# A change to a kernel

A Trainium2 kernel in Tile for eight cores. Each change is traced through the code before it is run; then its result is given, and at the end why.

## The inputs

From the reference program:

~~~python
kernel_name = 'mk_adj_preln_d2_adj_256_422be1'
~~~

The reference program's inputs, by name, type and shape, before any split over the cores:

~~~text
x: bfloat16 [64, 256, 256]
adj: bfloat16 [64, 256, 256]
L0_gnn_W: bfloat16 [256, 256]
L0_gnn_b: bfloat16 [256]
L1_gnn_w_se: bfloat16 [3, 256]
L1_gnn_b_se: bfloat16 [3]
L1_gnn_conv1_w: bfloat16 [256, 256, 1]
L1_gnn_bn1_g: bfloat16 [256]
L1_gnn_bn1_b: bfloat16 [256]
L1_gnn_bn1_m: bfloat16 [256]
L1_gnn_bn1_v: bfloat16 [256]
L1_gnn_conv2_w: bfloat16 [256, 256, 17]
L1_gnn_bn2_g: bfloat16 [256]
L1_gnn_bn2_b: bfloat16 [256]
L1_gnn_bn2_m: bfloat16 [256]
L1_gnn_bn2_v: bfloat16 [256]
L1_gnn_w_msg: bfloat16 [256, 256]
L1_gnn_b_msg: bfloat16 [256]
L1_gnn_w_ih: bfloat16 [768, 512]
L1_gnn_b_ih: bfloat16 [768]
L1_gnn_w_hh: bfloat16 [768, 256]
L1_gnn_b_hh: bfloat16 [768]
~~~

## The kernel

This version passes the check below.

~~~python
from contextlib import ExitStack
import concourse.bass as bass
import concourse.tile as tile
from concourse import mybir
BF = mybir.dt.bfloat16
F32 = mybir.dt.float32
ACTF = mybir.ActivationFunctionType
ALU = mybir.AluOpType
AX = mybir.AxisListType
EPS = 1e-5
C8 = ("core_a", "core_b", "hbm")
NB = 8
def input_shard_spec():
    return {
        "x": (C8, None, None),
        "adj": (C8, None, None),
        "L1_gnn_conv2_w": ("core_a", "core_b", None),
        "L1_gnn_w_ih": ("hbm", ("core_a", "core_b")),
    }
def kernel(tc, ins, outs):
    nc = tc.nc
    out = outs[0]
    x_d, adj_d = ins["x"], ins["adj"]
    groups = [list(range(8))]
    gp = nc.gpsimd
    half = nc.scalar.partition_id() % 2
    vq = nc.vector.partition_id()
    vhalf = vq % 2
    vquad = vq // 4
    with ExitStack() as ctx:
        cst = ctx.enter_context(tc.tile_pool(name="cst", bufs=1))
        wk = ctx.enter_context(tc.tile_pool(name="wk", bufs=2))
        su_ctx = ctx.enter_context(ExitStack())
        ps = ctx.enter_context(tc.tile_pool(name="ps", bufs=8, space=bass.MemoryType.PSUM))
        def bank(dt=F32):
            n = 512 if dt == F32 else 1024
            return ps.tile([128, n], dt, name="bk", tag="bk")
        su = su_ctx.enter_context(tc.tile_pool(name="su", bufs=1))
        CW = 128 * 17
        c2nat = su.tile([128, CW], BF, name="c2nat")
        x = cst.tile([128, NB, 2, 256], BF, name="x")
        adj = cst.tile([128, NB, 2, 256], BF, name="adj")
        wnat = su.tile([128, 3, 2, 256], BF, name="wnat")
        bnall = cst.tile([128, 2, 2], BF, name="bnall")
        brow = cst.tile([128, 515], BF, name="brow")
        ihnat = su.tile([128, 3, 128], BF, name="ihnat")
        hhnat = su.tile([128, 6, 256], BF, name="hhnat")
        vrow = su.tile([64, 128], BF, name="vrow")
        def load_adj(eng, p):
            sl = slice(2 * p, 2 * p + 2)
            eng.dma_start(out=adj[:, sl].rearrange("p b t m -> p b (t m)"), in_=adj_d[sl].rearrange("b (p t) m -> p b (t m)", p=128))
        def load_x(eng, p):
            sl = slice(2 * p, 2 * p + 2)
            eng.dma_start(out=x[:, sl].rearrange("p b t m -> p b (t m)"), in_=x_d[sl].rearrange("b (p t) m -> p b (t m)", p=128))
        nc.vector.memset(vrow[:], 0.0)
        nc.vector.memset(brow[:], 0.0)
        mhalf = cst.tile([128, 8], F32, name="mhalf")
        nc.vector.memset(mhalf[:], -0.5)
        sel = cst.tile([128, 2], F32, name="sel")
        nc.vector.memset(sel[:, 0:1], 1.0)
        nc.vector.memset(sel[:, 1:2], 0.0)
        ones = cst.tile([128, 128], BF, name="ones")
        nc.vector.memset(ones[:], 0.0)
        nc.vector.memset(ones[0:1, :], 1.0)
        onec = cst.tile([128, 1], BF, name="onec")
        nc.vector.memset(onec[:], 1.0)
        ident = cst.tile([128, 128], BF, name="ident")
        gp.memset(ident[:], 1.0)
        gp.affine_select(out=ident[:], in_=ident[:], compare_op=ALU.is_equal, fill=0.0,
                         base=0, pattern=[[-1, 128]], channel_multiplier=1)
        load_x(nc.sync, 0)
        load_adj(nc.scalar, 0)
        nc.sync.dma_start(out=bnall[:, 0], in_=ins["L1_gnn_bn2_g"].rearrange("(c p) -> p c", p=128))
        nc.sync.dma_start(out=bnall[:, 1], in_=ins["L1_gnn_bn2_v"].rearrange("(c p) -> p c", p=128))
        nc.scalar.dma_start(out=c2nat[:], in_=ins["L1_gnn_conv2_w"].rearrange("o i k -> o (i k)"))
        nc.sync.dma_start(out=wnat[:, 0], in_=ins["L0_gnn_W"].rearrange("(t p) f -> p t f", p=128))
        load_adj(nc.scalar, 1)
        load_x(nc.sync, 1)
        nc.sync.dma_start(out=ihnat[:], in_=ins["L1_gnn_w_ih"].rearrange("(j p) i -> p j i", p=128))
        nc.sync.dma_start(out=brow[0:1, 0:256], in_=ins["L0_gnn_b"][:].unsqueeze(0))
        nc.sync.dma_start(out=wnat[:, 1], in_=ins["L1_gnn_conv1_w"].rearrange("(t p) f o -> p t (f o)", p=128))
        nc.sync.dma_start(out=wnat[:, 2], in_=ins["L1_gnn_w_msg"].rearrange("(t p) f -> p t f", p=128))
        vec_names = ["L1_gnn_bn1_g", "L1_gnn_bn1_b", "L1_gnn_bn1_m", "L1_gnn_bn1_v",
                     "L1_gnn_bn2_g", "L1_gnn_bn2_b", "L1_gnn_bn2_m", "L1_gnn_bn2_v",
                     "L1_gnn_b_ih", "L1_gnn_b_hh", "L1_gnn_w_se"]
        voff = {}
        r = 0
        for n in vec_names:
            a = ins[n]
            k = 1
            for s in a.shape:
                k *= s
            k //= 128
            v = a[:] if len(a.shape) == 1 else a[:, :].flatten()
            nc.sync.dma_start(out=vrow[r:r + k, :], in_=v.rearrange("(k p) -> k p", p=128))
            voff[n] = r
            r += k
        nc.sync.dma_start(out=hhnat[:], in_=ins["L1_gnn_w_hh"].rearrange("(j p) i -> p j i", p=128))
        nc.sync.dma_start(out=brow[0:1, 256:512], in_=ins["L1_gnn_b_msg"][:].unsqueeze(0))
        nc.sync.dma_start(out=brow[0:1, 512:515], in_=ins["L1_gnn_b_se"][:].unsqueeze(0))
        def late_loads():
            for p in (2, 3):
                load_adj(nc.scalar, p)
                load_x(nc.scalar, p)
        c2c = su.tile([128, 9, 128], BF, name="c2c")
        sdiag = cst.tile([128, 128], BF, name="sdiag")
        GG = su.tile([128, 3, 3, 128], F32, name="GG")
        tmp = [su.tile([128, 3, 128], F32, name=f"tmp{i}") for i in range(5)]
        c2mine = [su.tile([128, 2, 3, 128], BF, name=f"c2mine{i}") for i in range(3)]
        c2all = [cst.tile([128, 8, 6 * 128], BF, name=f"c2all{i}") for i in range(3)]
        pw = cst.tile([128, 8], F32, name="pw")
        pwo = cst.tile([128, 8], F32, name="pwo")
        c2v = c2nat[:].rearrange("p (i k) -> p k i", k=17)
        bnown = cst.tile([128, 2], BF, name="bnown")
        mk = cst.tile([128, 1], F32, name="mk")
        nc.vector.tensor_copy(mk[:], sel[:, bass.ds(vhalf, 1)])
        def prep_c2a():
            nc.scalar.copy(c2c[:, 0:8], c2v[:, bass.ds(half * 9, 8)])
        def prep_c2s():
            nc.vector.tensor_copy(bnown[:], bnall[:, :, bass.ds(vquad, 1)].rearrange("p a b -> p (a b)"))
            nc.vector.tensor_scalar(pw[:, 4:5], bnown[:, 1:2], EPS, None, op0=ALU.add)
            gp.tensor_tensor(pwo[:, 4:5], pw[:, 4:5], mhalf[:, 4:5], op=ALU.pow)
        def prep_c2b():
            nc.vector.tensor_scalar(c2c[:, 8:9], c2v[:, 8:9], mk[:], None, op0=ALU.mult)
            nc.vector.tensor_mul(pwo[:, 5:6], bnown[:, 0:1], pwo[:, 4:5])
            nc.vector.tensor_scalar(sdiag[:], ident[:], pwo[:, 5:6], 1.0 / 24.0, op0=ALU.mult, op1=ALU.mult)
        def prep_c2t():
            for g in range(3):
                bk = bank()
                for j in range(3):
                    nc.tensor.matmul(bk[:, j * 128:j * 128 + 128], c2c[:, 3 * g + j], sdiag[:], start=True, stop=True)
                if g < 2:
                    nc.vector.tensor_copy(GG[:, g].rearrange("p k o -> p (k o)"), bk[:, 0:384])
                else:
                    nc.scalar.copy(GG[:, g].rearrange("p k o -> p (k o)"), bk[:, 0:384])
        def prep_c2c():
            g0, g1, g2 = GG[:, :, 0], GG[:, :, 1], GG[:, :, 2]
            e, m1, h, d1, s4 = [t[:] for t in tmp]
            V = nc.vector
            nc.scalar.activation(s4, g2, ACTF.Copy, scale=4.0)
            nc.scalar.activation(d1, g1, ACTF.Copy, scale=2.0)
            V.tensor_add(e, g0, g2)
            V.tensor_scalar(m1, g1, -4.0, None, op0=ALU.mult)
            V.tensor_scalar(e, e, -4.0, None, op0=ALU.mult)
            V.tensor_add(c2mine[0][:, 0], e, m1)
            V.tensor_sub(c2mine[0][:, 1], e, m1)
            gp.tensor_tensor(h, g0, s4, op=ALU.add)
            gp.tensor_tensor(c2mine[1][:, 0], h, d1, op=ALU.add)
            send(c2all[0], c2mine[0][:].rearrange("p k g o -> p (k g o)"))
            gp.tensor_tensor(c2mine[1][:, 1], h, d1, op=ALU.subtract)
            send(c2all[1], c2mine[1][:].rearrange("p k g o -> p (k g o)"))
        def prep_c2d():
            nc.scalar.activation(c2mine[2][:, 0], GG[:, :, 0], ACTF.Copy, scale=6.0)
            nc.scalar.activation(c2mine[2][:, 1], GG[:, :, 2], ACTF.Copy, scale=24.0)
        wT = cst.tile([128, 3, 2, 256], BF, name="wT")
        gmine = cst.tile([128, 3, 128], BF, name="gmine")
        gall = cst.tile([128, 8, 3 * 128], BF, name="gall")
        hhT = cst.tile([128, 2, 6, 128], BF, name="hhT")
        def prep_small(w):
            bk = bank(BF)
            for ic in range(2):
                for oc in range(2):
                    nc.tensor.transpose(bk[:, ic * 256 + oc * 128: ic * 256 + oc * 128 + 128],
                                        wnat[:, w, oc, ic * 128:ic * 128 + 128], ident[:])
            nc.scalar.copy(wT[:, w].rearrange("p a b -> p (a b)"), bk[:, 0:512])
        def prep_gru():
            bk = bank(BF)
            for j in range(3):
                nc.tensor.transpose(bk[:, j * 128:j * 128 + 128], ihnat[:, j], ident[:])
            nc.scalar.copy(gmine[:].rearrange("p k o -> p (k o)"), bk[:, 0:384])
        def prep_hh():
            for c in range(2):
                bk = bank(BF)
                for j in range(6):
                    nc.tensor.transpose(bk[:, j * 128:j * 128 + 128], hhnat[:, j, c * 128:c * 128 + 128], ident[:])
                nc.vector.tensor_copy(hhT[:, c].rearrange("p k o -> p (k o)"), bk[:, 0:768])
        bbc = cst.tile([128, 256], F32, name="bbc")
        def prep_bbc():
            pb = bank()
            nc.tensor.matmul(pb[:, 0:256], ones[:], brow[:, 0:256], start=True, stop=True)
            nc.scalar.copy(bbc[:], pb[:, 0:256])
        ex = {}
        def open_exchange():
            ex["stack"] = ExitStack()
            ex["cc"] = ex["stack"].enter_context(tc.collective(replica_groups=groups, shared_outs=[t[:] for t in c2all + [gall]], sems=4))
            ex["sent"] = []
        def send(dst, s):
            sem = ex["cc"].sems[len(ex["sent"])]
            ex["sent"].append((dst, sem))
            ex["cc"].remote_dma_broadcast_einops(dst[:], s, remote_sem=sem, repeat="R p f -> S p R f")
        def end_exchange():
            send(c2all[2], c2mine[2][:].rearrange("p k g o -> p (k g o)"))
            send(gall, gmine[:].rearrange("p k o -> p (k o)"))
            for dst, sem in ex["sent"]:
                ex["cc"].wait_inc(sem, 16, acquire=[dst[:]])
            ex["stack"].close()
        def c2w(g, k, ic, oc):
            slot, j = 4 * oc + 2 * ic + g // 3, 3 * (k // 2 % 2 if k < 4 else k - 4) + g % 3
            return c2all[k % 2 if k < 4 else 2][:, slot, j * 128:j * 128 + 128]
        def gw(k, gi, oc):
            j = gi * 2 + oc
            if k >= 4:
                return hhT[:, k - 4, j]
            return gall[:, 2 * k + j // 3, (j % 3) * 128:(j % 3) * 128 + 128]
        vc = cst.tile([128, 64], F32, name="vc")
        vd = cst.tile([128, 32], F32, name="vd")
        wse = cst.tile([128, 2, 3], BF, name="wse")
        BN1S, BN1B, BN2B, BR, BZ, BNI, BNH, BNH2 = 0, 2, 6, 8, 10, 12, 14, 16
        def TT(op, o, a, b):
            gp.tensor_tensor(o, a, b, op=op)
        def prep_vec():
            def V(n, i=0, k=2):
                o = voff["L1_gnn_" + n] + i
                return vc[:, o:o + k]
            bk = bank(BF)
            nc.tensor.transpose(bk[:, 0:64], vrow[:], ident[0:64, 0:64])
            nc.scalar.copy(vc[:], bk[:, 0:64])
            gp.tensor_copy(wse[:].rearrange("p c s -> p s c"), V("w_se", 0, 6).rearrange("p (s c) -> p s c", c=2))
            gp.tensor_scalar(pw[:, 0:2], V("bn1_v"), EPS, 0.0, op0=ALU.add, op1=ALU.add)
            gp.tensor_scalar(pw[:, 2:4], V("bn2_v"), EPS, 0.0, op0=ALU.add, op1=ALU.add)
        def prep_vec2():
            def V(n, i=0, k=2):
                o = voff["L1_gnn_" + n] + i
                return vc[:, o:o + k]
            gp.tensor_tensor(pwo[:, 0:4], pw[:, 0:4], mhalf[:, 0:4], op=ALU.pow)
            TT(ALU.mult, vd[:, 0:2], V("bn1_g"), pwo[:, 0:2])
            TT(ALU.mult, vd[:, 4:6], V("bn2_g"), pwo[:, 2:4])
            TT(ALU.mult, vd[:, 2:4], V("bn1_m"), vd[:, 0:2])
            TT(ALU.mult, vd[:, 6:8], V("bn2_m"), vd[:, 4:6])
            TT(ALU.subtract, vd[:, 2:4], V("bn1_b"), vd[:, 2:4])
            TT(ALU.subtract, vd[:, 6:8], V("bn2_b"), vd[:, 6:8])
            TT(ALU.add, vd[:, 8:12], V("b_ih", 0, 4), V("b_hh", 0, 4))
            gp.tensor_scalar(vd[:, 8:12], vd[:, 8:12], 0.5, 0.0, op0=ALU.mult, op1=ALU.add)
            gp.tensor_copy(vd[:, 12:14], V("b_ih", 4))
            gp.tensor_copy(vd[:, 14:16], V("b_hh", 4))
            gp.tensor_scalar(vd[:, 16:18], vd[:, 14:16], 0.5, 0.0, op0=ALU.mult, op1=ALU.add)
        hTs = [cst.tile([128, 2, 2, 2, 128], BF, name=f"hT{p}") for p in range(4)]
        ats = [cst.tile([128, 2, 2, 256], BF, name=f"at{p}") for p in range(4)]
        dscs = [cst.tile([128, 12], F32, name=f"dsc{p}") for p in range(4)]
        us = {}
        st0 = {}
        def s0t1(p):
            pa = st0[p, "pa"] = bank(BF)
            for i in range(2):
                for mc in range(2):
                    for t in range(2):
                        o = i * 512 + mc * 256 + t * 128
                        nc.tensor.transpose(pa[:, o:o + 128], adj[:, 2 * p + i, t].rearrange("p (m c) -> p c m", c=2)[:, mc], ident[:])
        def s0t2(p):
            nc.scalar.copy(ats[p][:].rearrange("p i a b -> p (i a b)"), st0.pop((p, "pa"))[:])
        def s0t3(p):
            dI = wk.tile([128, 2, 2, 128], BF, name="dI")
            st0[p, "dI"] = dI
            diag = ats[p][:].rearrange("p i a (t n) -> p i (a t) n", t=2)[:, :, 0::3]
            for i in range(2):
                gp.tensor_tensor(dI[:, i], diag[:, i], ident[:].unsqueeze(1).broadcast_to([128, 2, 128]), op=ALU.add)
        def s0t(p):
            s0t1(p)
            s0t2(p)
            if p > 0:
                s0t3(p)
        def s0d(p):
            mv = wk.tile([128, 4, 2], F32, name="mv")
            q = wk.tile([128, 8], F32, name="q")
            qo = wk.tile([128, 8], F32, name="qo")
            msk = wk.tile([128, 4], F32, name="msk")
            st0[p] = mv, qo, msk
            sts = []
            for j in range(4):
                st = wk.tile([128, 6], F32, name="st", bufs=8)
                sts.append(st)
                nc.vector.bn_stats(st[:], x[:, 2 * p + j // 2, j % 2])
            for j in range(4):
                nc.vector.bn_aggr(mv[:, j], sts[j][:])
            nc.vector.tensor_scalar(q[:, 0:4], mv[:, :, 1], EPS, None, op0=ALU.add)
            gp.tensor_tensor(qo[:, 0:4], q[:, 0:4], mhalf[:, 0:4], op=ALU.pow)
            yield
            if p < 1:
                nc.vector.tensor_reduce(msk[:], adj[:, 2 * p:2 * p + 2].rearrange("p b t m -> p (b t) m"), AX.X, ALU.add)
                deg = msk[:]
            else:
                deg = bank()[:, 0:4]
                for j in range(4):
                    for mc in range(2):
                        nc.tensor.matmul(deg[:, j:j + 1], ats[p][:, j // 2, mc, (j % 2) * 128:(j % 2) * 128 + 128], onec[:], start=(mc == 0), stop=(mc == 1))
            nc.vector.tensor_scalar(q[:, 4:8], deg, 1.0, 1e-37, op0=ALU.add, op1=ALU.max)
            nc.vector.tensor_scalar(msk[:], deg, 1.0, 0.0, op0=ALU.add, op1=ALU.is_gt)
            gp.tensor_tensor(qo[:, 4:8], q[:, 4:8], mhalf[:, 4:8], op=ALU.pow)
            yield
        def s0d_all(p):
            for _ in s0d(p):
                pass
        def s0u(p, on_dve=(), js=(0, 1, 2, 3)):
            mv, qo, msk = st0[p]
            dsc = dscs[p]
            if 0 in js:
                us[p] = wk.tile([128, 4, 256], BF, name="u")
                nc.vector.tensor_mul(dsc[:, 0:4], qo[:, 4:8], msk[:])
                nc.vector.tensor_mul(dsc[:, 4:8], dsc[:, 0:4], qo[:, 0:4])
                nc.vector.scalar_tensor_tensor(dsc[:, 8:12], mv[:, :, 0], -1.0, dsc[:, 4:8], op0=ALU.mult, op1=ALU.mult)
            u = us[p]
            for j in js:
                if j in on_dve:
                    nc.vector.tensor_scalar(u[:, j], x[:, 2 * p + j // 2, j % 2], dsc[:, 4 + j:5 + j], dsc[:, 8 + j:9 + j], op0=ALU.mult, op1=ALU.add)
                    nc.vector.tensor_scalar(u[:, j], u[:, j], 0.0, None, op0=ALU.max)
                else:
                    nc.scalar.activation(u[:, j], x[:, 2 * p + j // 2, j % 2], ACTF.Relu, bias=dsc[:, 8 + j:9 + j], scale=dsc[:, 4 + j:5 + j])
        mv2s = {}
        def s2a(p):
            u = us[p]
            for i in range(2):
                pg = bank()
                for fc in range(2):
                    if p == 0:
                        og = pg[:, fc * 256:fc * 256 + 256]
                        lw = [u[:, 2 * i + mc, fc * 128:fc * 128 + 128] for mc in range(2)]
                        nc.tensor.matmul(og, lw[0], ats[p][:, i, 0], start=True, stop=False)
                        nc.tensor.matmul(og[:, 0:128], lw[0], ident[:], start=False, stop=False)
                        nc.tensor.matmul(og[:, 128:256], lw[1], ident[:], start=False, stop=False)
                        nc.tensor.matmul(og, lw[1], ats[p][:, i, 1], start=False, stop=True)
                        continue
                    for t in range(2):
                        og = pg[:, fc * 256 + t * 128:fc * 256 + t * 128 + 128]
                        for mc in range(2):
                            r = st0[p, "dI"][:, i, t] if t == mc else ats[p][:, i, mc, t * 128:t * 128 + 128]
                            nc.tensor.matmul(og, u[:, 2 * i + mc, fc * 128:fc * 128 + 128], r, start=(mc == 0), stop=(mc == 1))
                ag = wk.tile([128, 2, 256], BF, name="ag")
                st0[p, "ag", i] = ag
                nc.scalar.copy(ag[:].rearrange("p a b -> p (a b)"), pg[:])
        def s2y(p):
            dsc = dscs[p]
            mv2 = wk.tile([128, 4, 2], F32, name="mv2")
            mv2s[p] = mv2
            r2 = wk.tile([128, 4], F32, name="r2")
            st0[p, "r2"] = r2
            q2 = wk.tile([128, 4], F32, name="q2")
            for i in range(2):
                b = 2 * p + i
                py = bank()
                w = wk.tile([128, 2, 256], BF, name="w")
                ag = st0[p, "ag", i]
                for t in range(2):
                    o = py[:, t * 256:t * 256 + 256]
                    for fc in range(2):
                        nc.tensor.matmul(o, ag[:, fc, t * 128:t * 128 + 128], wT[:, 0, fc], start=(fc == 0), stop=(fc == 1))
                for t in range(2):
                    o = py[:, t * 256:t * 256 + 256]
                    nc.vector.scalar_tensor_tensor(w[:, t], o, dsc[:, 2 * i + t:2 * i + t + 1], bbc[:], op0=ALU.mult, op1=ALU.add)
                yield
                nc.vector.scalar_tensor_tensor(x[:, b].rearrange("p t d -> p (t d)"), w[:].rearrange("p t d -> p (t d)"), 0.0,
                                               x[:, b].rearrange("p t d -> p (t d)"), op0=ALU.max, op1=ALU.add)
                sts = []
                for t in range(2):
                    st = wk.tile([128, 6], F32, name="st", bufs=8)
                    sts.append(st)
                    nc.vector.bn_stats(st[:], x[:, b, t])
                for t in range(2):
                    nc.vector.bn_aggr(mv2[:, 2 * i + t], sts[t][:])
                nc.vector.tensor_scalar(q2[:, 2 * i:2 * i + 2], mv2[:, 2 * i:2 * i + 2, 1], EPS, None, op0=ALU.add)
                gp.tensor_tensor(r2[:, 2 * i:2 * i + 2], q2[:, 2 * i:2 * i + 2], mhalf[:, 0:2], op=ALU.pow)
                yield
        def s2y_all(p):
            for _ in s2y(p):
                pass
        def s3a(p):
            mv2, r2 = mv2s[p], st0[p, "r2"]
            nm = wk.tile([128, 2], F32, name="nm")
            nc.vector.scalar_tensor_tensor(nm[:], mv2[:, 0:2, 0], -1.0, r2[:, 0:2], op0=ALU.mult, op1=ALU.mult)
            for j in range(2):
                u2 = wk.tile([128, 256], BF, name="u2", bufs=4)
                st0[p, "u2", j] = u2
                nc.scalar.activation(u2[:], x[:, 2 * p, j], ACTF.Relu, bias=nm[:, j:j + 1], scale=r2[:, j:j + 1])
        def s3u(p, js=(0, 1, 2, 3)):
            mv2, r2 = mv2s[p], st0[p, "r2"]
            for j in js:
                u2 = wk.tile([128, 256], BF, name="u2", bufs=4)
                st0[p, "u2", j] = u2
                nc.vector.tensor_scalar(u2[:], x[:, 2 * p + j // 2, j % 2], mv2[:, j, 0:1], r2[:, j:j + 1], op0=ALU.subtract, op1=ALU.mult)
        def s3t(p, i=None):
            bs = range(2) if i is None else (i,)
            n = len(bs) * 256
            pt = bank(BF)
            for jj, j in enumerate(j for b in bs for j in (2 * b, 2 * b + 1)):
                u2 = st0[p, "u2", j]
                for dc in range(2):
                    o = dc * n + jj * 128
                    nc.tensor.transpose(pt[:, o:o + 128], u2[:, dc * 128:dc * 128 + 128], ident[:])
            o = hTs[p][:] if i is None else hTs[p][:, :, i:i + 1]
            if i is None:
                nc.scalar.activation(o.rearrange("p a b t n -> p (a b t n)"), pt[:], ACTF.Relu)
            else:
                nc.scalar.activation(o.rearrange("p a b t n -> p a (b t n)"), pt[:, 0:512].rearrange("p (a n) -> p a n", a=2), ACTF.Relu)
        HW = 274
        hps = [cst.tile([128, 2, 2, HW], BF, name=f"hp{i}") for i in range(2)]
        Fs = [cst.tile([128, 4, 128], BF, name=f"F{i}") for i in range(2)]
        TAs = [cst.tile([128, 512], BF, name=f"TA{i}") for i in range(2)]
        TBs = [cst.tile([128, 512], BF, name=f"TB{i}") for i in range(2)]
        def prep_l1():
            for i in range(2):
                gp.memset(hps[i][:, :, :, 0:8], 0.0)
                gp.memset(hps[i][:, :, :, 264:HW], 0.0)
                gp.memset(Fs[i][:], 0.0)
                gp.memset(Fs[i][:, :, 11:13], 1.0)
                gp.memset(Fs[i][:, :, 64 + 9:64 + 11], -1.0)
                gp.memset(TAs[i][:], 0.0)
                gp.memset(TBs[i][:], 0.0)
        st4 = {}
        def conv1(p, on_dve=(), i=None):
            hT, hp = hTs[p], hps[p % 2]
            bs = slice(0, 2) if i is None else slice(i, i + 1)
            nb = 2 if i is None else 1
            for oc in range(2):
                b1 = bank()[:, 0:nb * 256]
                for ic in range(2):
                    nc.tensor.matmul(b1, wT[:, 1, ic, oc * 128:oc * 128 + 128], hT[:, ic, bs].rearrange("p b t n -> p (b t n)"),
                                     start=(ic == 0), stop=(ic == 1))
                o = hp[:, oc, bs, 8:264].rearrange("p b (n t) -> p b t n", t=2)
                iv = b1.rearrange("p (b t n) -> p b t n", b=nb, t=2)
                sc, bi = vd[:, BN1S + oc:BN1S + oc + 1], vd[:, BN1B + oc:BN1B + oc + 1]
                if oc in on_dve:
                    nc.vector.tensor_scalar(o, iv, sc, bi, op0=ALU.mult, op1=ALU.add)
                    nc.vector.tensor_scalar(hp[:, oc, bs, 8:264], hp[:, oc, bs, 8:264], 0.0, None, op0=ALU.max)
                else:
                    nc.scalar.activation(o, iv, ACTF.Relu, bias=bi, scale=sc)
        def c1T(p, i=None):
            hp = hps[p % 2]
            if i in (None, 0):
                st4[p, "TT"] = [wk.tile([128, 2, 2, 272], BF, name=n, bufs=1)
                                for n in ("te", "tf", "th4", "tf2", "t0", "t1_", "t2", "t3", "t4")]
            e, f, h4, f2, t0, t1, t2, t3, t4 = st4[p, "TT"]
            fl = lambda t: t[:].rearrange("p c b n -> p (c b) n") if i is None else t[:, :, i]
            h, ev, fv, f2v = fl(hp), fl(e), fl(f), fl(f2)
            out_ = lambda t: fl(t)[:, :, 0:270]
            V = nc.vector
            st4[p, "T"] = [(t1, 0), (t3, 0), (t2, 0), (t4, 0), (t0, 0), (t0, 1)]
            V.tensor_scalar(fl(h4), h[:, :, 0:272], 4.0, None, op0=ALU.mult)
            V.tensor_sub(ev, h[:, :, 2:274], fl(h4))
            V.tensor_add(out_(t1), ev[:, :, 2:272], ev[:, :, 1:271])
            V.tensor_tensor(out_(t2), ev[:, :, 2:272], ev[:, :, 1:271], op=ALU.subtract)
            V.tensor_sub(fv, h[:, :, 2:274], h[:, :, 0:272])
            V.tensor_scalar(f2v, fv, 2.0, None, op0=ALU.mult)
            V.tensor_add(out_(t3), fv[:, :, 2:272], f2v[:, :, 1:271])
            (nc.vector if i is not None else gp).tensor_tensor(out_(t4), fv[:, :, 2:272], f2v[:, :, 1:271], op=ALU.subtract)
            gp.tensor_tensor(out_(t0), ev[:, :, 2:272], ev[:, :, 0:270], op=ALU.subtract)
        def m_s(p):
            hT = hTs[p]
            def tok(dc, j):
                return hT[:, dc, j // 2, j % 2]
            pss = bank()
            for j in range(4):
                o = pss[:, j * 3:j * 3 + 3]
                for dc in range(2):
                    nc.tensor.matmul(o, tok(dc, j), wse[:, dc], start=(dc == 0), stop=False)
                nc.tensor.matmul(o, ones[:], brow[:, 512:515], start=False, stop=True)
            Fp, TA, TB = Fs[p % 2], TAs[p % 2], TBs[p % 2]
            s = wk.tile([128, 4, 3], F32, name="s")
            sq3 = wk.tile([128, 4, 3], F32, name="sq3")
            sq = wk.tile([128, 4, 1], F32, name="sq")
            nc.vector.tensor_copy(s[:], pss[:, 0:12].rearrange("p (j k) -> p j k", k=3))
            g = gp
            g.tensor_copy(Fp[:, :, 0:3], s[:])
            g.tensor_copy(Fp[:, :, 3:6], s[:])
            g.tensor_tensor(Fp[:, :, 6:9], s[:], Fp[:, :, 0:3], op=ALU.subtract)
            g.tensor_tensor(sq3[:], s[:], s[:], op=ALU.mult)
            g.tensor_tensor(sq[:], sq3[:, :, 0:1], sq3[:, :, 1:2], op=ALU.add)
            g.tensor_tensor(sq[:], sq[:], sq3[:, :, 2:3], op=ALU.add)
            g.tensor_copy(Fp[:, :, 9:10], sq[:])
            g.tensor_tensor(Fp[:, :, 10:11], sq[:], Fp[:, :, 9:10], op=ALU.subtract)
            g.tensor_tensor(Fp[:, :, 64:67], Fp[:, :, 0:3], Fp[:, :, 0:3], op=ALU.add)
            g.tensor_tensor(Fp[:, :, 67:70], Fp[:, :, 6:9], Fp[:, :, 6:9], op=ALU.add)
            g.tensor_tensor(Fp[:, :, 70:73], Fp[:, :, 0:3], Fp[:, :, 0:3], op=ALU.add)
            g.tensor_scalar(Fp[:, :, 75:77], Fp[:, :, 9:11], -1.0, 1.0, op0=ALU.mult, op1=ALU.mult)
        def m_m(p):
            hT = hTs[p]
            def tok(dc, j):
                return hT[:, dc, j // 2, j % 2]
            msg = wk.tile([128, 4, 256], BF, name="msg")
            st4[p, "msg"] = msg
            for i in range(2):
                pm = bank()
                for t in range(2):
                    o = pm[:, t * 256:t * 256 + 256]
                    for dc in range(2):
                        nc.tensor.matmul(o, tok(dc, 2 * i + t), wT[:, 2, dc], start=(dc == 0), stop=False)
                    nc.tensor.matmul(o, ones[:], brow[:, 256:512], start=False, stop=True)
                nc.scalar.activation(msg[:, 2 * i:2 * i + 2].rearrange("p a b -> p (a b)"), pm[:], ACTF.Relu)
        def m_t(p):
            Fp, TA, TB = Fs[p % 2], TAs[p % 2], TBs[p % 2]
            pf = bank(BF)
            for j in range(4):
                nc.tensor.transpose(pf[:, j * 128:j * 128 + 128], Fp[:, j], ident[:])
            nc.scalar.copy(TA[0:64, :], pf[0:64, 0:512])
            nc.scalar.copy(TB[0:64, :], pf[64:128, 0:512])
        def nd(p):
            TA, TB = TAs[p % 2], TBs[p % 2]
            As = st4[p, "A"] = []
            for i in range(2):
                pd = bank()
                for mt in range(2):
                    nc.tensor.matmul(pd[:, mt * 256:mt * 256 + 256], TA[:, i * 256 + mt * 128:i * 256 + mt * 128 + 128],
                                     TB[:, i * 256:i * 256 + 256], start=True, stop=True)
                A = wk.tile([128, 2, 256], BF, name="A")
                nc.scalar.activation(A[:].rearrange("p a b -> p (a b)"), pd[:], ACTF.Exp)
                gp.tensor_mul(A[:].rearrange("p a b -> p (a b)"), A[:].rearrange("p a b -> p (a b)"),
                                     ats[p][:, i].rearrange("p a b -> p (a b)"))
                As.append(A)
        def nx(p):
            msg, As = st4[p, "msg"], st4[p, "A"]
            xn = wk.tile([128, 2, 512], BF, name="xn")
            st4[p, "xn"] = xn
            for dc in range(2):
                pn = bank()
                for i in range(2):
                    for mt in range(2):
                        nc.tensor.matmul(pn[:, i * 256:i * 256 + 256], msg[:, 2 * i + mt, dc * 128:dc * 128 + 128], As[i][:, mt],
                                         start=(mt == 0), stop=(mt == 1))
                nc.scalar.copy(xn[:, dc], pn[:])
        class Conv2:
            def __init__(self, p, b0, nb, oc):
                self.hT, self.T = hTs[p], st4[p, "T"]
                if (p, "xc") not in st4:
                    st4[p, "xc"] = wk.tile([128, 2, 2, 2, 128], BF, name="xc")
                self.xc = st4[p, "xc"]
                self.nb, self.n, self.bs, self.oc = nb, nb * 64, slice(b0, b0 + nb), oc
            def flat(self, a):
                return a[:, self.oc, self.bs].rearrange("p b t n -> p (b t n)")
            def quad(self, a):
                return a[:, 0:4 * self.n].rearrange("p (b t m s) -> p t s b m", b=self.nb, t=2, s=2)
            def v(self, t, k):
                return t[:, k * self.n:k * self.n + self.n].rearrange("p (b m) -> p b m", b=self.nb)
            def plane(self, k, dst, first):
                for g in range(6):
                    for ic in range(2):
                        tt, off = self.T[k]
                        o0 = 3 * g + off
                        nc.tensor.matmul(dst, c2w(g, k, ic, self.oc), tt[:, ic, self.bs, o0:o0 + 253:4], start=first,
                                         stop=(k != 4 and g == 5 and ic == 1))
                        first = False
            def a(self):
                self.A = bank()
                for k in (0, 2, 1, 3):
                    self.plane(k, self.v(self.A, k), True)
            def a_out(self):
                A, n, oc, v = self.A, self.n, self.oc, self.v
                S = wk.tile([128, 256], F32, name="S")[:, 0:2 * n]
                sm = wk.tile([128, 256], F32, name="sm")[:, 0:2 * n]
                df = wk.tile([128, 256], F32, name="df")[:, 0:2 * n]
                self.cb = wk.tile([128, 512], F32, name="cb")[:, 0:4 * n]
                cv = self.quad(self.cb)
                nc.scalar.activation(S[:, 0:n], A[:, 0:n], ACTF.Identity, bias=vd[:, BN2B + oc:BN2B + oc + 1])
                nc.scalar.copy(S[:, n:2 * n], A[:, n:2 * n])
                nc.vector.tensor_add(sm, A[:, 2 * n:4 * n], S)
                nc.vector.tensor_sub(df, S, A[:, 2 * n:4 * n])
                nc.vector.tensor_add(cv[:, 0, 0], v(sm, 0), v(sm, 1))
                nc.vector.scalar_tensor_tensor(cv[:, 1, 0], v(df, 1), 2.0, v(df, 0), op0=ALU.mult, op1=ALU.add)
                nc.vector.scalar_tensor_tensor(cv[:, 0, 1], v(sm, 1), 4.0, v(sm, 0), op0=ALU.mult, op1=ALU.add)
                nc.vector.scalar_tensor_tensor(cv[:, 1, 1], v(df, 1), 8.0, v(df, 0), op0=ALU.mult, op1=ALU.add)
            def b(self):
                self.B = bank()
                nc.tensor.matmul(self.B[:, 0:4 * self.n], ident[:], self.flat(self.hT), start=True, stop=False)
                self.plane(4, self.quad(self.B)[:, 0, 0], False)
                self.plane(5, self.quad(self.B)[:, 1, 1], False)
            def b_out(self):
                y = self.flat(self.xc)
                nc.vector.tensor_add(y, self.B[:, 0:4 * self.n], self.cb)
                nc.vector.tensor_scalar(y, y, 0.0, None, op0=ALU.max)
        def gates(p, lo=0, hi=512):
            hT, xn, xc = hTs[p], st4[p, "xn"], st4[p, "xc"]
            if lo == 0:
                st4[p, "f"] = wk.tile([128, 2, 512], BF, name="f")
            f = st4[p, "f"]
            n = hi - lo
            fl = lambda a: a.rearrange("p b t n -> p (b t n)")[:, lo:hi]
            rhs = [xn[:, 0, lo:hi], xn[:, 1, lo:hi], fl(xc[:, 0]), fl(xc[:, 1]), fl(hT[:, 0]), fl(hT[:, 1])]
            kix = [2, 3, 0, 1, 4, 5]
            ends = []
            for oc in range(2):
                def gate(gi, ks, bk=None, last=True):
                    first = bk is None
                    if first:
                        bk = bank()[:, 0:n]
                    for m, k in enumerate(ks):
                        nc.tensor.matmul(bk, gw(kix[k], gi, oc), rhs[k], start=first and m == 0, stop=last and m == len(ks) - 1)
                    return bk
                rt = wk.tile([128, 512], BF, name="rt")[:, 0:n]
                zt = wk.tile([128, 512], BF, name="zt")[:, 0:n]
                nt = wk.tile([128, 512], BF, name="nt")[:, 0:n]
                t1 = wk.tile([128, 512], F32, name="t1")[:, 0:n]
                d1 = wk.tile([128, 512], BF, name="d1")[:, 0:n]
                ph = gate(2, [4, 5])
                pz = gate(1, [4, 5, 0, 1], last=False)
                pr = gate(0, [4, 5, 0, 1, 2, 3])
                nc.scalar.activation(rt, pr, ACTF.Tanh, bias=vd[:, BR + oc:BR + oc + 1], scale=0.5)
                nc.vector.tensor_scalar(rt, rt, 0.5, 0.5, op0=ALU.mult, op1=ALU.add)
                nc.vector.scalar_tensor_tensor(t1, ph, vd[:, BNH + oc:BNH + oc + 1], rt, op0=ALU.add, op1=ALU.mult)
                if ends:
                    ends.pop()()
                yield
                pi = gate(2, [0, 1, 2, 3])
                nc.vector.tensor_add(t1, pi, t1)
                nc.scalar.activation(nt, t1, ACTF.Tanh, bias=vd[:, BNI + oc:BNI + oc + 1])
                yield
                gate(1, [2, 3], pz)
                nc.scalar.activation(zt, pz, ACTF.Tanh, bias=vd[:, BZ + oc:BZ + oc + 1], scale=0.5)
                def end(oc=oc, d1=d1, nt=nt, zt=zt):
                    nc.vector.tensor_sub(d1, fl(hT[:, oc]), nt)
                    nc.vector.tensor_scalar(zt, zt, 0.5, 0.5, op0=ALU.mult, op1=ALU.add)
                    nc.vector.tensor_mul(d1, d1, zt)
                    nc.vector.tensor_add(f[:, oc, lo:hi], nt, d1)
                ends.append(end)
                if oc == 1:
                    end()
                yield
        def gates_last(p, lo, hi):
            hT, xn, xc = hTs[p], st4[p, "xn"], st4[p, "xc"]
            if lo == 0:
                st4[p, "f"] = wk.tile([128, 2, 512], BF, name="f")
            f = st4[p, "f"]
            n = hi - lo
            fl = lambda a: a.rearrange("p b t n -> p (b t n)")[:, lo:hi]
            rhs = [xn[:, 0, lo:hi], xn[:, 1, lo:hi], fl(xc[:, 0]), fl(xc[:, 1]), fl(hT[:, 0]), fl(hT[:, 1])]
            kix = [2, 3, 0, 1, 4, 5]
            def gate(gi, ks, oc, bk=None, last=True):
                first = bk is None
                if first:
                    bk = bank()[:, 0:n]
                for m, k in enumerate(ks):
                    nc.tensor.matmul(bk, gw(kix[k], gi, oc), rhs[k], start=first and m == 0, stop=last and m == len(ks) - 1)
                return bk
            T = [{k: wk.tile([128, 512], F32 if k == "t1" else BF, name=k)[:, 0:n] for k in ("rt", "zt", "nt", "t1", "d1")} for _ in range(2)]
            for oc, t in enumerate(T):
                ph = gate(2, [4, 5], oc)
                nc.scalar.activation(t["t1"], ph, ACTF.Identity, bias=vd[:, BNH2 + oc:BNH2 + oc + 1], scale=0.5)
                t["pr"] = gate(0, [4, 5, 0, 1, 2], oc, last=False)
            yield
            for oc, t in enumerate(T):
                gate(0, [3], oc, t["pr"])
                nc.scalar.activation(t["rt"], t["pr"], ACTF.Tanh, bias=vd[:, BR + oc:BR + oc + 1], scale=0.5)
            for oc, t in enumerate(T):
                nc.vector.scalar_tensor_tensor(t["t1"], t["rt"], 1.0, t["t1"], op0=ALU.add, op1=ALU.mult)
            yield
            def zgate(oc):
                t = T[oc]
                pz = gate(1, [4, 5, 0, 1, 2, 3], oc)
                nc.scalar.activation(t["zt"], pz, ACTF.Tanh, bias=vd[:, BZ + oc:BZ + oc + 1], scale=0.5)
                nc.vector.tensor_scalar(t["zt"], t["zt"], 0.5, 0.5, op0=ALU.mult, op1=ALU.add)
            def finish(oc):
                t = T[oc]
                nc.vector.tensor_mul(t["d1"], t["d1"], t["zt"])
                nc.vector.tensor_add(f[:, oc, lo:hi], t["nt"], t["d1"])
            zgate(0)
            for oc, t in enumerate(T):
                pi = gate(2, [0, 1, 2, 3], oc)
                nc.vector.tensor_add(t["t1"], pi, t["t1"])
                nc.scalar.activation(t["nt"], t["t1"], ACTF.Tanh, bias=vd[:, BNI + oc:BNI + oc + 1])
            yield
            for oc, t in enumerate(T):
                nc.vector.tensor_sub(t["d1"], fl(hT[:, oc]), t["nt"])
                if oc == 0:
                    finish(0)
            zgate(1)
            finish(1)
            yield
        outv = out.rearrange("(r i) (p t) d -> i p r (t d)", r=8, p=128)
        cur = {}
        def open_out(n):
            if "stack" in cur:
                cur["stack"].close()
            cur["stack"] = ExitStack()
            cur["bufs"] = [late.tile([128, 8 * 512], BF, name="every") for _ in range(4)]
            cur["cc"] = cur["stack"].enter_context(tc.collective(replica_groups=groups, shared_outs=[t[:] for t in cur["bufs"]], sems=n))
            cur["sems"] = list(cur["cc"].sems)
        def outp(p, i, t0=0, nt=2):
            b = 2 * p + i
            f, cc = st4[p, "f"], cur["cc"]
            w = nt * 256
            po = bank(BF)
            om = wk.tile([128, 2, 256], BF, name="om")[:, 0:nt]
            every = cur["bufs"][b % 4][:, t0 * 2048:t0 * 2048 + 8 * w].rearrange("p (r f) -> p r f", r=8)
            for t in range(nt):
                for dc in range(2):
                    o = (2 * i + t0 + t) * 128
                    nc.tensor.transpose(po[:, t * 256 + dc * 128:t * 256 + dc * 128 + 128], f[:, dc, o:o + 128], ident[:])
            nc.vector.tensor_add(om.rearrange("p t d -> p (t d)"), po[:, 0:w], x[:, b, t0:t0 + nt].rearrange("p t d -> p (t d)"))
            sem = cur["sems"].pop(0)
            cc.remote_dma_broadcast_einops(every, om.rearrange("p t d -> p (t d)"), remote_sem=sem, repeat="R p f -> S p R f")
            cc.wait_inc(sem, 16, acquire=[every])
            nc.sync.dma_start(out=outv[b][:, :, t0 * 256:t0 * 256 + w], in_=every)
        ET = mybir.EngineType
        with tc.manual_schedule(engines={ET.PE, ET.DVE, ET.Activation, ET.Pool}):
            prep_l1()
            s0t(0)
            d0 = s0d(0)
            next(d0)
            prep_c2a()
            next(d0)
            prep_c2s()
            prep_small(0)
            prep_bbc()
            s0u(0, (), (0, 1))
            prep_c2b()
            s0u(0, (2, 3), (2, 3))
            prep_c2t()
            open_exchange()
            prep_c2c()
            s2a(0)
            prep_c2d()
            y0 = s2y(0)
            next(y0)
            prep_gru()
            end_exchange()
            prep_vec()
            next(y0)
            prep_vec2()
            next(y0)
            s3a(0)
            next(y0, None)
            prep_small(1)
            s3t(0, 0)
            conv1(0, (), 0)
            d1 = s0d(1)
            next(d1)
            s3u(0, (2, 3))
            prep_small(2)
            c1T(0, 0)
            s0t1(1)
            s3t(0, 1)
            s0t2(1)
            conv1(0, (1,), 1)
            next(d1)
            m_s(0)
            late_loads()
            C0 = [[Conv2(0, b, 1, oc) for oc in range(2)] for b in range(2)]
            C0[0][0].a()
            m_m(0)
            c1T(0, 1)
            s0u(1)
            s0t3(1)
        with tc.manual_schedule(engines={ET.PE, ET.DVE, ET.Activation}):
            for p in range(4):
                q = p + 1
                def steps():
                    nxt = q < 4
                    nn = q + 1 < 4
                    d = d2 if p == 0 else s0d(q + 1) if nn else iter((0, 0))
                    if p == 0:
                        yield lambda: (s3t(q), next(d))
                        yield lambda: (conv1(q), m_s(q))
                        yield lambda: (c1T(q), m_m(q))
                        yield lambda: (m_t(q), s0u(2, (), (0, 1)))
                        yield lambda: s0u(2, (), (2, 3))
                        yield lambda: nd(q)
                    elif nxt:
                        yield lambda: (s0t(q + 1) if nn else None, s2a(q))
                        yield lambda: (outp(p - 1, 0), s2y_all(q))
                        yield lambda: (nx(p), outp(p - 1, 1))
                        yield lambda: (s3a(q), s3u(q, (2, 3)), next(d))
                        yield lambda: (s3t(q), next(d))
                        yield lambda: (conv1(q), m_s(q))
                        yield lambda: (c1T(q), m_m(q))
                        yield lambda: (m_t(q), s0u(q + 1, (), (0, 1)) if nn else None)
                        yield lambda: s0u(q + 1, (), (2, 3)) if nn else None
                        yield lambda: nd(q)
                st = steps()
                if p == 1:
                    su_ctx.close()
                    late = ctx.enter_context(tc.tile_pool(name="late", bufs=4))
                    open_out(4)
                if p == 0:
                    (c00, c01), (c10, c11) = C0
                    c01.a()
                    c10.a()
                    c00.a_out()
                    m_t(0)
                    s2a(1)
                    c01.a_out()
                    c11.a()
                    c00.b()
                    c00.b_out()
                    nd(0)
                    prep_hh()
                    c10.a_out()
                    c01.b()
                    c01.b_out()
                    s2y_all(1)
                    c10.b()
                    c10.b_out()
                    c11.a_out()
                    c11.b()
                    c11.b_out()
                    nx(0)
                    d2 = s0d(2)
                    next(d2)
                    s3a(1)
                    s3u(1, (2, 3))
                    s0t(2)
                elif p < 3:
                    for oc in range(2):
                        c = Conv2(p, 0, 2, oc)
                        c.a()
                        c.a_out()
                        next(st)()
                        c.b()
                        c.b_out()
                        next(st)()
                if p < 3:
                    for _ in gates(p):
                        next(st)()
                else:
                    open_out(6)
                    (c00, c01), (c10, c11) = [[Conv2(p, b, 1, oc) for oc in range(2)] for b in range(2)]
                    g0, g1 = gates_last(p, 0, 256), gates_last(p, 256, 512)
                    c00.a()
                    c00.b()
                    c10.a()
                    outp(p - 1, 0)
                    outp(p - 1, 1)
                    c00.a_out()
                    c00.b_out()
                    c01.a()
                    c01.b()
                    c01.a_out()
                    c01.b_out()
                    nx(p)
                    c10.b()
                    c10.a_out()
                    c10.b_out()
                    for _ in g0:
                        pass
                    c11.a()
                    c11.b()
                    c11.a_out()
                    c11.b_out()
                    outp(p, 0, 0, 1)
                    outp(p, 0, 1, 1)
                    for _ in g1:
                        pass
                    outp(p, 1, 0, 1)
                    outp(p, 1, 1, 1)
                    cur["stack"].close()
~~~

## The check

Each version is built for the chip and then run in the instruction-level simulator with its race detector on. The run must end, and the outputs must be finite and agree with the reference within bounds. A version can fail by a data race, a semaphore race, a deadlock, NaN or inf, wrong values, a read of memory that it has not written, or a refusal by the build. The simulator fills memory that was never written with NaN and refuses most reads of bytes that still belong to an earlier tile. Tile gives a tile its slot at its first write; tiles of one tag take their slots in the order in which the code first writes them, while other ready work may be reordered; a deadlock over slots is found when the kernel is built.

## Change 1, to the kernel above

~~~diff
--- before.py
+++ after.py
@@ -545,7 +545,7 @@
                 S = wk.tile([128, 256], F32, name="S")[:, 0:2 * n]
                 sm = wk.tile([128, 256], F32, name="sm")[:, 0:2 * n]
                 df = wk.tile([128, 256], F32, name="df")[:, 0:2 * n]
-                self.cb = wk.tile([128, 512], F32, name="cb")[:, 0:4 * n]
+                self.cb = wk.tile([128, 512], F32, name="cb", bufs=4)[:, 0:4 * n]
                 cv = self.quad(self.cb)
                 nc.scalar.activation(S[:, 0:n], A[:, 0:n], ACTF.Identity, bias=vd[:, BN2B + oc:BN2B + oc + 1])
                 nc.scalar.copy(S[:, n:2 * n], A[:, n:2 * n])
@@ -771,28 +771,32 @@
                     c01.a()
                     c10.a()
                     c00.a_out()
-                    m_t(0)
                     s2a(1)
                     c01.a_out()
+                    c10.a_out()
                     c11.a()
+                    y1 = s2y(1)
+                    next(y1)
+                    m_t(0)
                     c00.b()
+                    next(y1)
+                    c11.a_out()
+                    next(y1)
+                    c01.b()
+                    next(y1)
+                    nd(0)
                     c00.b_out()
-                    nd(0)
+                    c01.b_out()
+                    c10.b()
                     prep_hh()
-                    c10.a_out()
-                    c01.b()
-                    c01.b_out()
-                    s2y_all(1)
-                    c10.b()
+                    s3a(1)
+                    s3u(1, (2, 3))
+                    c11.b()
                     c10.b_out()
-                    c11.a_out()
-                    c11.b()
                     c11.b_out()
                     nx(0)
                     d2 = s0d(2)
                     next(d2)
-                    s3a(1)
-                    s3u(1, (2, 3))
                     s0t(2)
                 elif p < 3:
                     for oc in range(2):
~~~

### Trace

1. Hunks in order. Hunk 1: tag `cb` in pool `wk` goes from 2 slots to 4, each [128,512] F32, 2048 bytes per partition. Hunk 2, p == 0 only: `c10.a_out()` moves up to follow `c01.a_out()`; `s2y_all(1)` becomes `y1 = s2y(1)` with four `next(y1)`; `m_t(0)` moves after the first of them; `c11.a_out()` moves ahead of `c01.b()`; `c00.b_out()` and `c01.b_out()` follow `nd(0)`; `prep_hh()`, `s3a(1)`, `s3u(1, (2, 3))` precede `c11.b()`; the old `s3a`/`s3u` lines go. PSUM tag `bk` keeps 8 slots. No semaphore line changes.

2. Space for hunk 1. `cb` grows 4096 → 8192 bytes, so the sum is formed with 32-byte padding.
 - `cst`: x and adj 16384; c2all 36864; gall 6144; gmine 768; wT 3072; hhT 3072; bbc 1024; hTs 8192; ats 8192; hps 4416; Fs 2048; TAs and TBs 4096; brow 1056; dscs 256; ones, ident, sdiag 768; vc, vd, wse 416; eight small tiles 256. Total 97024.
 - `wk`: nine c1T tiles 19584; u, msg, xn, xc, f, t1 at 4096 each, 24576; dI, ag, w, A, rt, zt, nt, d1, om, S, sm, df at 2048 each, 24576; u2 2048; st 256; cb 8192; small tiles (mv, q, qo, msk, mv2, r2, q2, nm, s, sq3, sq) 832. Total 80064.
 - `su` is 30720, closed before `late` opens; `late` is 4 × 8192 = 32768.
 - Peak 97024 + 80064 + 32768 = 209856. The Trainium skill's SBUF page gives 224 − 16, about 208 KiB usable, which is 212992. About 3136 bytes remain. It fits, though narrowly, and the page's figure is approximate.

3. Are four `cb` slots enough? First writes on DVE run c00, c01, c10, c11, and the first `cb` reader to release a slot is `c00.b_out()`, after `c11.a_out()`. Four are live at once against exactly four slots. With two slots c10's write would have waited on a later DVE instruction, so `bufs=4` is what closes this. `S`, `sm`, `df` keep two slots: c10's `S` needs c00's DVE reads, which are earlier on DVE. No cycle.

4. PSUM slots, PE order. Entering: A00 live, the two `m_m(0)` banks drained by ACT. c01.a and c10.a make three. `c00.a_out` drops A00; s2a(1) adds two, drained by the `ag` copies. c01.a_out and c10.a_out drop two more. c11.a leaves A11; the first `py` is read by the DVE `w` lines at once; `pf` is read by two ACT copies; B00 is added. Then A11 goes, the second `py` comes and goes, B01 is added, and nd adds two. Then B00 and B01 go, B10 comes, prep_hh adds two, then B11 and nx's two. Even without drains between neighbours the needed live count stays below 8, and every release precedes, in code order, any allocation that must have it.

5. Does the generator reach its end? `s2y` yields twice per i: first `next` i=0 matmuls and `w`; second i=0 x update, stats and `r2[:, 0:2]`; third i=1 matmuls and `w`; fourth i=1 update and `r2[:, 2:4]`. Nothing follows the last yield. So x[2], x[3], `mv2` and `r2` are fully written before `s3a(1)` and `s3u(1, (2, 3))`, and `mv2s[1]` and `st0[1, "r2"]` are set at the first `next`.

6. Moved readers. `s2y(1)` reads `st0[p, "ag", i]`, both set by `s2a(1)` just above. `m_t(0)` fills TA/TB before `nd(0)`, still in that order. `nx(0)` still follows `nd(0)`. Each `b_out` follows its own `a_out` (cb) and `b` (B): c10 and c11 both do. `d2` is made before `steps()` first advances. hhT is written before `gates(0)`, and hhnat's pool closes only at p == 1.

7. Cross-engine cycles. ACT's order is S00, ag×2, S01, S10, TA/TB, S11, Exp×2, u2×2, xn. S11 waits on c11.a, earlier on PE; nd on PE waits on TA/TB, earlier on ACT; Exp waits on nd. DVE's first `w` needs py, hence ag, placed before it. Pool is outside the manual list, and its `r2` and A products depend only on earlier DVE and ACT work. Tags ag, w, A, u2, st stay within their slots.

8. Could B00 left open over other matmuls lose its sum? `b()` emits ident, plane 4 and plane 5 without a break, and other groups sit in other banks, as the PSUM page's first_mm rule needs. The t0 tiles (one slot) are next written by `c1T(1)`, after `c11.b`.

9. Weighing: no fault found. The riskiest new access is the fourth live `cb`, closed by `bufs=4`; the leftover risk is the 3 KiB space margin. The forecast is a pass.

Verdict before the run: it passes the check (chance of passing: 88 in 100).

### Result

The version passed the check.

## Why change 1 passed

A near version deadlocked:

~~~text
concourse.bass_interp.DeadlockException: Deadlock detected!
Tile cb_780 (needed by I-785, InstTensorTensor from kernel.py::554) is waiting for a slot of tag 'cb' (without tag= or offset=, a tile's tag is its name) of pool 'wk' (bufs=2); all of that tag's slots are held by cb_734, cb_768.
Tile bk_1014 (needed by I-1015, InstMatmult from kernel.py::560) is waiting for a slot of tag 'bk' (without tag= or offset=, a tile's tag is its name) of pool 'ps' (bufs=8); all of that tag's slots are held by bk_789, bk_841, bk_856, bk_903, bk_911, bk_962, bk_988, bk_996.
If the tiles on a line above must be live at the same time, raise bufs= for their tag or give some of them another tag.
[cut]
~~~

From that version to this one:

~~~diff
--- before.py
+++ after.py
@@ -546,5 +546,5 @@
                 sm = wk.tile([128, 256], F32, name="sm")[:, 0:2 * n]
                 df = wk.tile([128, 256], F32, name="df")[:, 0:2 * n]
-                self.cb = wk.tile([128, 512], F32, name="cb")[:, 0:4 * n]
+                self.cb = wk.tile([128, 512], F32, name="cb", bufs=4)[:, 0:4 * n]
                 cv = self.quad(self.cb)
                 nc.scalar.activation(S[:, 0:n], A[:, 0:n], ACTF.Identity, bias=vd[:, BN2B + oc:BN2B + oc + 1])
~~~

The weak place is tag `cb`. Each `a_out()` first writes a `cb` tile with `nc.vector.tensor_add(cv[:, 0, 0], ...)`, and only the matching `b_out()` reads it last, also on DVE. `manual_schedule` fixes DVE in code order. The change runs four `a_out()` calls (c00, c01, c10, c11) before `c00.b_out()`, so four tiles are live, and `bufs=4` gives each a slot.

The near version differs only in that argument. Its message says `cb_780` waits while `cb_734` and `cb_768` hold both slots, stopped at an InstTensorTensor. By code order the holders are c00 and c01, and the waiter c10. The instruction that would free a slot, `c00.b_out()`, stands behind that waiter on DVE. The second line, eight `bk` slots full at a matmul, likely follows from DVE no longer draining banks. Only `cb` was changed, and the build then passed.

The kernel before the change was safe with two slots because `c00.b_out()` came before `c10.a_out()`, `c01.b_out()` before `c11.a_out()`.

The deciding rule comes from the code's order and the message: tiles live together on one ordered engine need as many slots. The SBUF sum is 209856 of about 212,800 bytes.

On a chip. No chip run of this version is shown, and a pass in the simulator leaves that open.

The trace in hindsight. The forecast was right. Step 3 decided it: it ran the DVE order, counted "exactly four slots", and named what two would have done, "waited on a later DVE instruction", which agrees with the slot wait in the near version's message. Recounting step 2 gives the same 97024, 80064, 30720 and 209856, leaving about 3,000 bytes, and the build settles its doubt over the approximate limit. The build also settles the cycle questions of steps 4 and 7 for this version. No step rested on left-out lines.

To carry over. When a reorder moves the writers of a rotating tag ahead of the readers that release it on one manually ordered engine, count the tiles live before the first release and compare with `bufs`, then re-add the space.
